# A change to a kernel

A Trainium2 kernel in Tile for eight cores. Each change is traced through the code before it is run; then its result is given, and at the end why.

## The inputs

From the reference program:

~~~python
kernel_name = 'mk_adj_preln_d4_adj_r2_39b4b2'
~~~

The reference program's inputs, by name, type and shape, before any split over the cores:

~~~text
x: bfloat16 [2048, 256]
adj: bfloat16 [2048, 2048]
L0_gnn_Wks: bfloat16 [8, 256, 64]
L0_gnn_Wqs: bfloat16 [8, 256, 64]
L0_gnn_Wvs: bfloat16 [8, 256, 64]
L0_gnn_Wo: bfloat16 [8, 64, 256]
L1_gnn_W: bfloat16 [256, 256]
L1_gnn_b: bfloat16 [256]
L2_gnn_W1: bfloat16 [128, 256]
L2_gnn_b1: bfloat16 [128]
L2_gnn_W2: bfloat16 [256, 128]
L2_gnn_b2: bfloat16 [256]
L3_gnn_W_node: bfloat16 [256, 256]
L3_gnn_b_node: bfloat16 [256]
L3_gnn_K: bfloat16 [4, 256, 256]
L3_gnn_A_self: bfloat16 [4, 256]
L3_gnn_A_neigh: bfloat16 [4, 256]
~~~

## The kernel

This version passes the check below. Lines that stand in the diff are not repeated here, as marked.

~~~python
import math
import concourse.bass as bass
import concourse.tile as tile
from concourse import mybir
BF = mybir.dt.bfloat16
F32 = mybir.dt.float32
ALU = mybir.AluOpType
ACTF = mybir.ActivationFunctionType
GROUPS = [list(range(8))]
EPS = 1e-5
def input_shard_spec():
    eight = ("core_a", "core_b", "hbm")
    return {"x": (eight, None), "adj": (eight, None)}
# ... lines 14 to 20 stand in the diff
        tc.psum_pool(name="ps_s", bufs=2) as ps_s,
# ... lines 22 to 42 stand in the diff
        nc.sync.dma_start(out=w1l[:], in_=ins["L1_gnn_W"].rearrange("(t p) o -> p t o", p=128))
        b1l = cp.tile([1, 256], BF, name="b1l")
        nc.sync.dma_start(out=b1l[:], in_=ins["L1_gnn_b"][None, :])
        w2a = cp.tile([128, 256], BF, name="w2a")
        nc.sync.dma_start(out=w2a[:], in_=ins["L2_gnn_W1"][:, :])
        b2a = cp.tile([128, 1], BF, name="b2a")
        nc.sync.dma_start(out=b2a[:], in_=ins["L2_gnn_b1"][:, None])
        w2b = cp.tile([128, 2, 128], BF, name="w2b")
        nc.sync.dma_start(out=w2b[:], in_=ins["L2_gnn_W2"].rearrange("(t p) k -> p t k", p=128))
        b2b = cp.tile([1, 256], BF, name="b2b")
        nc.sync.dma_start(out=b2b[:], in_=ins["L2_gnn_b2"][None, :])
        wn = cp.tile([128, 2, 256], BF, name="wn")
        nc.sync.dma_start(out=wn[:], in_=ins["L3_gnn_W_node"].rearrange("(t p) o -> p t o", p=128))
        bn = cp.tile([128, 2], BF, name="bn")
        nc.sync.dma_start(out=bn[:], in_=ins["L3_gnn_b_node"].rearrange("(t p) -> p t", p=128), allow_slow_non_contiguous=True)
        k3 = cp.tile([128, 4, 2, 256], BF, name="k3")
# ... lines 59 to 336 stand in the diff
~~~

## The check

Each version is built for the chip and then run in the instruction-level simulator with its race detector on. The run must end, and the outputs must be finite and agree with the reference within bounds. A version can fail by a data race, a semaphore race, a deadlock, NaN or inf, wrong values, a read of memory that it has not written, or a refusal by the build. The simulator fills memory that was never written with NaN and refuses most reads of bytes that still belong to an earlier tile. Tile gives a tile its slot at its first write; tiles of one tag take their slots in the order in which the code first writes them, while other ready work may be reordered; a deadlock over slots is found when the kernel is built.

## Change 1, to the kernel above

~~~diff
--- before.py
+++ after.py
@@ -14,7 +14,8 @@
 def kernel(tc: tile.TileContext, ins: dict, outs: list) -> None:
     nc = tc.nc
     x, adj, out = ins["x"], ins["adj"], outs[0]
-    pid = nc.partition_id()
+    pid = nc.vector.partition_id()
+    E = mybir.EngineType
     with (
         tc.sbuf_pool(name="const", bufs=1) as cp,
         tc.sbuf_pool(name="work", bufs=3) as wp,
@@ -22,21 +23,25 @@
         tc.psum_pool(name="ps_o", bufs=2) as ps_o,
         tc.psum_pool(name="ps_p", bufs=1) as ps_p,
         tc.psum_pool(name="ps_x", bufs=1) as ps_x,
+        tc.manual_schedule(engines={E.PE, E.Activation, E.DVE, E.Pool, E.SP}),
     ):
         nc.scalar.preload_act_table_set("natural_log_exp_and_others")
         xo = cp.tile([128, 2, 256], BF, name="xo")
         nc.sync.dma_start(out=xo[:], in_=x.rearrange("(t p) f -> p t f", p=128))
         wk = cp.tile([128, 2, 8, 64], BF, name="wk")
-        wv = cp.tile([128, 8, 2, 64], BF, name="wv")
-        wqr = cp.tile([128, 8, 2, 64], BF, name="wqr")
+        wv = cp.tile([128, 2, 8, 64], BF, name="wv")
         wq = cp.tile([128, 2, 8, 64], BF, name="wq")
-        for t in range(2):
-            nc.scalar.dma_start(out=wk[:, t], in_=ins["L0_gnn_Wks"].rearrange("h (p t) k -> t p h k", t=2)[t])
-        nc.sync.dma_start(out=wv[:], in_=ins["L0_gnn_Wvs"].rearrange("h (p t) k -> p h t k", t=2))
-        nc.scalar.dma_start(out=wqr[:], in_=ins["L0_gnn_Wqs"].rearrange("h (p t) k -> p h t k", t=2))
-        an = [cp.tile([128, 2048], BF, name=f"an{t}") for t in range(2)]
-        for t in range(2):
-            nc.sync.dma_start(out=an[t][:], in_=adj[t * 128:(t + 1) * 128, :])
+        def load_w(w, name, h0, h1):
+            for t in range(2):
+                nc.sync.dma_start(out=w[:, t, h0:h1, :], in_=ins[name][h0:h1, t * 128:(t + 1) * 128, :].rearrange("h p k -> p h k"))
+        load_w(wk, "L0_gnn_Wks", 0, 2)
+        load_w(wq, "L0_gnn_Wqs", 0, 2)
+        load_w(wv, "L0_gnn_Wvs", 0, 2)
+        an = cp.tile([128, 2, 2048], BF, name="an")
+        nc.sync.dma_start(out=an[:], in_=adj.rearrange("(t p) j -> p t j", p=128))
+        load_w(wk, "L0_gnn_Wks", 2, 8)
+        load_w(wv, "L0_gnn_Wvs", 2, 8)
+        load_w(wq, "L0_gnn_Wqs", 2, 8)
         wo = cp.tile([128, 4, 256], BF, name="wo")
         nc.sync.dma_start(out=wo[:], in_=ins["L0_gnn_Wo"].rearrange("h k o -> (h k) o").rearrange("(g p) o -> p g o", p=128))
         w1l = cp.tile([128, 2, 256], BF, name="w1l")
@@ -59,278 +64,376 @@
         nc.sync.dma_start(out=k3[:], in_=ins["L3_gnn_K"].rearrange("h (t p) f -> p h t f", p=128))
         idf = cp.tile([128, 128], F32, name="idf")
         ident = cp.tile([128, 128], BF, name="ident")
+        idx = cp.tile([128, 128], BF, name="idx")
+        ones = cp.tile([128, 128], BF, name="ones")
+        epst = cp.tile([128, 1], F32, name="epst")
         nc.vector.memset(idf[:], 1.0)
         nc.gpsimd.affine_select(out=idf[:], in_=idf[:], pattern=[[-1, 128]], compare_op=ALU.is_equal, fill=0.0, base=0, channel_multiplier=1)
-        nc.vector.tensor_copy(ident[:], idf[:])
-        epst = cp.tile([128, 1], F32, name="epst")
         nc.vector.memset(epst[:], EPS)
-        ones = cp.tile([128, 128], BF, name="ones")
         nc.vector.memset(ones[:], 1.0)
-        eye2 = cp.tile([128, 2, 256], BF, name="eye2")
-        nc.vector.memset(eye2[:], 0.0)
-        for t in range(2):
-            nc.vector.tensor_scalar(eye2[:, t, t * 128:(t + 1) * 128], idf[:], math.exp(0.01), None, ALU.mult)
-        qbd = cp.tile([128, 4, 512], BF, name="qbd")
-        nc.gpsimd.memset(qbd[:], 0.0)
-        for t in range(2):
-            nc.gpsimd.tensor_copy(wq[:, t], wqr[:, :, t, :])
+        qbd = [cp.tile([128, 512], BF, name=f"qbd{g}") for g in range(4)]
         myk = [cp.tile([128, 256], BF, name=f"myk{g}") for g in range(4)]
-        myv = [cp.tile([128, 2, 2, 65], BF, name=f"myv{g}") for g in range(4)]
-        for g in range(4):
-            nc.gpsimd.memset(myv[g][:, :, :, 64:65], 1.0)
+        myv = cp.tile([128, 4, 2, 2, 65], BF, name="myv")
+        nc.gpsimd.memset(myv[:, :, :, :, 64:65], 1.0)
+        nc.gpsimd.memset(qbd[0][:], 0.0)
         evk = [cp.tile([128, 8, 256], BF, name=f"evk{g}") for g in range(4)]
         evv = [cp.tile([128, 8, 2, 2, 65], BF, name=f"evv{g}") for g in range(4)]
-        def rstd(var, n, tag):
-            lv = wp.tile([128, n], F32, tag=f"lv{tag}", name=f"lv{tag}")
-            rs = wp.tile([128, n], F32, tag=f"rs{tag}", name=f"rs{tag}")
-            nc.scalar.activation(lv[:], var, ACTF.Ln, bias=epst[:])
-            nc.scalar.activation(rs[:], lv[:], ACTF.Exp, scale=-0.5)
-            return rs
-        def ln_relu(t, src, dst, factor=None):
-            st = wp.tile([128, 6], F32, tag=f"st{t}", name=f"st{t}")
-            mv = wp.tile([128, 2], F32, tag=f"mv{t}", name=f"mv{t}")
-            nc.vector.bn_stats(st[:], src)
-            nc.vector.bn_aggr(mv[:], st[:])
-            rs = rstd(mv[:, 1:2], 1, f"{t}")
-            rl = wp.tile([128, 256], BF if src.dtype == BF else F32, tag=f"rl{t}", name=f"rl{t}")
-            nc.vector.tensor_scalar(rl[:], src, mv[:, 0:1], 0.0, ALU.subtract, ALU.max)
-            if factor is None:
-                nc.vector.tensor_scalar(dst, rl[:], rs[:], None, ALU.mult)
-            else:
-                nc.vector.tensor_scalar(dst, rl[:], rs[:], factor, ALU.mult, ALU.mult)
+        def layernorm_relu(before, src, dst, factor=None, between=lambda: None):
+            st = [wp.tile([128, 6], F32, tag=f"st{t}", name=f"st{t}") for t in range(2)]
+            mv = [wp.tile([128, 2], F32, tag=f"mv{t}", name=f"mv{t}") for t in range(2)]
+            lv = [wp.tile([128, 1], F32, tag=f"lv{t}", name=f"lv{t}") for t in range(2)]
+            rs = [wp.tile([128, 1], F32, tag=f"rs{t}", name=f"rs{t}") for t in range(2)]
+            rl = [wp.tile([128, 256], src(0).dtype, tag=f"rl{t}", name=f"rl{t}") for t in range(2)]
+            def stats(t):
+                nc.vector.bn_stats(st[t][:], src(t))
+            def aggr(t):
+                nc.vector.bn_aggr(mv[t][:], st[t][:])
+                nc.scalar.activation(lv[t][:], mv[t][:, 1:2], ACTF.Ln, bias=epst[:])
+                nc.scalar.activation(rs[t][:], lv[t][:], ACTF.Exp, scale=-0.5)
+            def center(t):
+                nc.vector.tensor_scalar(rl[t][:], src(t), mv[t][:, 0:1], 0.0, ALU.subtract, ALU.max)
+            def scale(t):
+                if factor is None:
+                    nc.vector.tensor_scalar(dst(t), rl[t][:], rs[t][:], None, ALU.mult)
+                else:
+                    nc.vector.tensor_scalar(dst(t), rl[t][:], rs[t][:], factor(t), ALU.mult, ALU.mult)
+            before(0)
+            stats(0)
+            aggr(0)
+            before(1)
+            center(0)
+            stats(1)
+            scale(0)
+            between()
+            aggr(1)
+            center(1)
+            scale(1)
         hno = cp.tile([128, 2, 256], BF, name="hno")
-        for t in range(2):
-            ln_relu(t, xo[:, t, :], hno[:, t, :])
+        hto = cp.tile([128, 2, 256], BF, name="hto")
+        layernorm_relu(lambda t: nc.vector.tensor_copy(ident[:], idf[:]) if t else None, lambda t: xo[:, t, :], lambda t: hno[:, t, :])
         pt = ps_x.tile([128, 2, 256], BF, tag="x", name="pt")
         for t in range(2):
             for f in range(2):
-                nc.tensor.transpose(pt[:, f, t * 128:(t + 1) * 128], hno[:, t, f:256:2], ident[:])
-        hto = cp.tile([128, 2, 256], BF, name="hto")
-        nc.vector.tensor_copy(hto[:], pt[:])
-        def project_k(g, pool, tag):
-            pk = pool.tile([128, 256], F32, tag=tag, name="pk")
+                nc.tensor.transpose(pt[:, f, t * 128:(t + 1) * 128], hno[:, t, f * 128:(f + 1) * 128], ident[:])
+        nc.vector.tensor_copy(hto[:, 0, :], pt[:, 0, :])
+        nc.scalar.copy(hto[:, 1, :], pt[:, 1, :])
+        def project_k(g):
+            pk = ps_p.tile([128, 256], F32, tag="p", name="pk")
             for f in range(2):
                 nc.tensor.matmul(pk[:], lhsT=wk[:, f, 2 * g:2 * g + 2, :], rhs=hto[:, f, :], start=f == 0, stop=f == 1)
             nc.vector.tensor_copy(myk[g][:], pk[:])
-        project_k(0, ps_p, "p")
-        for t in range(2):
-            pv = ps_o.tile([128, 4, 2, 64], F32, tag="o", name="pv")
-            for f in range(2):
-                nc.tensor.matmul(pv[:], lhsT=hto[:, f, t * 128:(t + 1) * 128], rhs=wv[:, :, f, :], start=f == 0, stop=f == 1)
-            for g in range(4):
-                nc.scalar.copy(myv[g][:, t, :, 0:64], pv[:, g])
-        for g in range(1, 4):
-            project_k(g, ps_p, "p")
-        for g in range(4):
+        def project_q(g, copy):
             pq = ps_x.tile([128, 256], F32, tag="x", name="pq")
             for f in range(2):
                 nc.tensor.matmul(pq[:], lhsT=wq[:, f, 2 * g:2 * g + 2, :], rhs=hto[:, f, :], start=f == 0, stop=f == 1)
-            nc.vector.tensor_copy(qbd[0:64, g, 0:256], pq[0:64, :])
-            nc.vector.tensor_copy(qbd[64:128, g, 256:512], pq[64:128, :])
-        with tc.collective(replica_groups=GROUPS, shared_outs=[e[:] for e in evk + evv], sems=8) as cc:
-            incs = []
-            for g in range(4):
-                incs.append(cc.remote_dma_broadcast_einops(evk[g][:], myk[g][:], remote_sem=cc.sems[2 * g], repeat="R p f -> S p R f"))
-                incs.append(cc.remote_dma_broadcast_einops(
-                    evv[g][:].rearrange("p r t h k -> p r (t h k)"), myv[g][:].rearrange("p t h k -> p (t h k)"),
-                    remote_sem=cc.sems[2 * g + 1], repeat="R p f -> S p R f"))
-            for g in range(4):
-                cc.wait_inc(cc.sems[2 * g], incs[2 * g], acquire=[evk[g][:]])
-                cc.wait_inc(cc.sems[2 * g + 1], incs[2 * g + 1], acquire=[evv[g][:]])
+            copy(qbd[g][0:64, 0:256], pq[0:64, :])
+            copy(qbd[g][64:128, 256:512], pq[64:128, :])
+        def project_v(g0, g1, copy):
+            for t in range(2):
+                pv = ps_o.tile([128, g1 - g0, 2, 64], F32, tag="o", name="pv")
+                for f in range(2):
+                    nc.tensor.matmul(pv[:], lhsT=hto[:, f, t * 128:(t + 1) * 128], rhs=wv[:, f, 2 * g0:2 * g1, :], start=f == 0, stop=f == 1)
+                copy(myv[:, g0:g1, t, :, 0:64], pv[:])
         at = cp.tile([128, 16, 256], BF, name="at")
-        am = cp.tile([128, 16, 256], BF, name="am")
-        for c in range(4):
-            pa = ps_s.tile([128, 4, 256], BF, tag="s", name="pa")
+        am = [cp.tile([128, 4, 256], BF, name=f"am{c}") for c in range(4)]
+        anb = [cp.tile([128, 128], BF, name=f"anb{t}") for t in range(2)]
+        def self_loops():
+            nc.vector.tensor_scalar(idx[:], idf[:], math.exp(0.01), None, ALU.mult)
+            for t in range(2):
+                blk = an[:, t, bass.ds(pid * 256 + t * 128, 128)]
+                nc.vector.tensor_copy(anb[t][:], blk)
+                nc.vector.tensor_tensor(blk, anb[t][:], idx[:], ALU.max)
+        def adj_t(c, pool, tag, copy):
+            pa = pool.tile([128, 4, 256], BF, tag=tag, name="pa")
             for j in range(4):
                 for t in range(2):
-                    nc.tensor.transpose(pa[:, j, t * 128:(t + 1) * 128], an[t][:, (c * 4 + j) * 128:(c * 4 + j + 1) * 128], ident[:])
-            nc.vector.tensor_copy(am[:, c * 4:c * 4 + 4, :], pa[:])
-            nc.gpsimd.tensor_copy(at[:, c * 4:c * 4 + 4, :], am[:, c * 4:c * 4 + 4, :])
-        nc.vector.tensor_tensor(am[:, bass.ds(pid * 2, 2), :], am[:, bass.ds(pid * 2, 2), :], eye2[:], ALU.max)
+                    nc.tensor.transpose(pa[:, j, t * 128:(t + 1) * 128], an[:, t, (c * 4 + j) * 128:(c * 4 + j + 1) * 128], ident[:])
+            copy(am[c][:], pa[:])
+            nc.gpsimd.tensor_copy(at[:, c * 4:c * 4 + 4, :], am[c][:])
+        def own_block():
+            pa = ps_p.tile([128, 2, 128], BF, tag="p", name="pb")
+            for t in range(2):
+                nc.tensor.transpose(pa[:, t, :], anb[t][:], ident[:])
+            for t in range(2):
+                nc.vector.tensor_copy(at[:, bass.ds(pid * 2 + t, 1), t * 128:(t + 1) * 128], pa[:, t:t + 1, :])
         dg = cp.tile([128, 2], F32, name="dg")
         cpart = cp.tile([128, 16], BF, name="cpart")
         ri = cp.tile([128, 2], F32, name="ri")
         ide = cp.tile([128, 2], F32, name="ide")
         z = cp.tile([128, 2], F32, name="z")
+        zb = cp.tile([128, 256], BF, name="zb")
         a3 = cp.tile([128, 16, 256], BF, name="a3")
         bb1 = cp.tile([128, 256], F32, name="bb1")
         w12 = cp.tile([128, 2, 256], BF, name="w12")
         b12 = cp.tile([128, 256], F32, name="b12")
+        wnt = cp.tile([128, 2, 256], BF, name="wnt")
         w3 = cp.tile([128, 2, 256], BF, name="w3")
         b3 = cp.tile([128, 256], F32, name="b3")
-        def degrees():
-            pd = ps_p.tile([128, 18], F32, tag="p", name="pd")
+        rsm = cp.tile([128, 2], F32, name="rsm")
+        rnz = cp.tile([128, 2], F32, name="rnz")
+        de = cp.tile([128, 2], F32, name="de")
+        zd = cp.tile([128, 2, 128], BF, name="zd")
+        w2bt = cp.tile([128, 256], BF, name="w2bt")
+        b2r = cp.tile([128, 128], BF, name="b2r")
+        bnr = cp.tile([128, 2, 128], BF, name="bnr")
+        def degrees1():
+            pd = ps_p.tile([128, 2], F32, tag="p", name="pd")
             for t in range(2):
                 for m in range(16):
                     nc.tensor.matmul(pd[:, t:t + 1], lhsT=at[:, m, t * 128:(t + 1) * 128], rhs=ones[:, 0:1], start=m == 0, stop=m == 15, skip_group_check=True)
-            for m in range(16):
-                for t in range(2):
-                    nc.tensor.matmul(pd[:, 2 + m:3 + m], lhsT=an[t][:, m * 128:(m + 1) * 128], rhs=ones[:, 0:1], start=t == 0, stop=t == 1, skip_group_check=True)
-            nc.vector.tensor_copy(dg[:], pd[:, 0:2])
-            nc.vector.tensor_copy(cpart[:], pd[:, 2:18])
-            rsum = cp.tile([128, 2], F32, name="rsum")
-            nc.vector.tensor_scalar(rsum[:], dg[:], 1.0, None, ALU.add)
-            rnz = cp.tile([128, 2], F32, name="rnz")
-            nc.vector.tensor_scalar(rnz[:], rsum[:], 0.0, None, ALU.not_equal)
-            rsm = cp.tile([128, 2], F32, name="rsm")
-            nc.vector.tensor_scalar(rsm[:], rsum[:], 1e-30, None, ALU.max)
+            nc.vector.tensor_copy(dg[:], pd[:])
+        def degrees2():
+            nc.vector.tensor_scalar(rnz[:], dg[:], 1.0, 0.0, ALU.add, ALU.not_equal)
+            nc.vector.tensor_scalar(rsm[:], dg[:], 1.0, 1e-30, ALU.add, ALU.max)
             nc.gpsimd.memset(ri[:], -0.5)
             nc.gpsimd.tensor_tensor(ri[:], rsm[:], ri[:], ALU.pow)
-            nc.vector.tensor_tensor(ri[:], ri[:], rnz[:], ALU.mult)
             nc.vector.tensor_scalar(z[:], dg[:], 0.0, None, ALU.is_equal)
-            de = cp.tile([128, 2], F32, name="de")
             nc.vector.scalar_tensor_tensor(de[:], z[:], 2048.0, dg[:], ALU.mult, ALU.add)
             nc.vector.reciprocal(ide[:], de[:])
-            zd = cp.tile([128, 2, 128], BF, name="zd")
+        def degrees3():
             pz = ps_p.tile([128, 2, 128], F32, tag="p", name="pz")
             for t in range(2):
                 nc.vector.tensor_scalar(zd[:, t, :], ident[:], z[:, t:t + 1], None, ALU.mult)
                 nc.tensor.matmul(pz[:, t, :], lhsT=ones[:], rhs=zd[:, t, :], start=True, stop=True)
-            zb = cp.tile([128, 256], BF, name="zb")
             nc.vector.tensor_copy(zb[:], pz[:].rearrange("p t i -> p (t i)"))
+            nc.vector.tensor_tensor(ri[:], ri[:], rnz[:], ALU.mult)
             for m in range(0, 16, 2):
                 nc.gpsimd.tensor_tensor(a3[:, m:m + 2, :], at[:, m:m + 2, :], zb[:].unsqueeze(1).to_broadcast([128, 2, 256]), ALU.add)
-        def weights12():
-            pb = ps_p.tile([128, 256], F32, tag="p", name="pb")
+        def column_sums():
+            nc.vector.tensor_reduce(cpart[:], at[:], mybir.AxisListType.X, ALU.add)
+        def weights1():
+            pb = ps_p.tile([128, 256], F32, tag="p", name="pb1")
             nc.tensor.matmul(pb[:], lhsT=ones[0:1, :], rhs=b1l[:], start=True, stop=True)
             nc.vector.tensor_copy(bb1[:], pb[:])
+        def weights2a():
             pw = ps_p.tile([128, 256], BF, tag="p", name="pw")
             for t in range(2):
                 nc.tensor.transpose(pw[:, t * 128:(t + 1) * 128], w2b[:, t, :], ident[:])
-            w2bt = cp.tile([128, 256], BF, name="w2bt")
             nc.vector.tensor_copy(w2bt[:], pw[:])
+        def weights2b():
+            pw2 = ps_p.tile([128, 2, 256], F32, tag="p", name="pw2")
             for f in range(2):
-                pw2 = ps_p.tile([128, 256], F32, tag="p", name="pw2")
-                nc.tensor.matmul(pw2[:], lhsT=w2a[:, f * 128:(f + 1) * 128], rhs=w2bt[:], start=True, stop=True)
-                nc.vector.tensor_copy(w12[:, f, :], pw2[:])
-            b2r = cp.tile([128, 128], BF, name="b2r")
+                nc.tensor.matmul(pw2[:, f, :], lhsT=w2a[:, f * 128:(f + 1) * 128], rhs=w2bt[:], start=True, stop=True)
+            nc.vector.tensor_copy(w12[:], pw2[:])
+        def weights2c():
             nc.vector.tensor_copy(b2r[:], b2a[:].to_broadcast([128, 128]))
             pb2 = ps_p.tile([128, 256], F32, tag="p", name="pb2")
             nc.tensor.matmul(pb2[:], lhsT=b2r[:], rhs=w2bt[:], start=True, stop=False)
             nc.tensor.matmul(pb2[:], lhsT=ones[0:1, :], rhs=b2b[:], start=False, stop=True)
             nc.vector.tensor_copy(b12[:], pb2[:])
-        def weights3():
+        def weights3a():
             pwn = ps_p.tile([128, 2, 256], BF, tag="p", name="pwn")
             for t in range(2):
                 for f in range(2):
                     nc.tensor.transpose(pwn[:, f, t * 128:(t + 1) * 128], wn[:, t, f * 128:(f + 1) * 128], ident[:])
-            wnt = cp.tile([128, 2, 256], BF, name="wnt")
             nc.vector.tensor_copy(wnt[:], pwn[:])
-            for a in range(2):
-                pw3 = ps_p.tile([128, 256], F32, tag="p", name="pw3")
-                for h in range(4):
-                    for d in range(2):
-                        nc.tensor.matmul(pw3[:], lhsT=wnt[:, d, a * 128:(a + 1) * 128], rhs=k3[:, h, d, :], start=h + d == 0, stop=h == 3 and d == 1)
-                nc.vector.tensor_scalar(w3[:, a, :], pw3[:], 0.25, None, ALU.mult)
-            bnr = cp.tile([128, 2, 128], BF, name="bnr")
             nc.vector.tensor_copy(bnr[:], bn[:].unsqueeze(2).to_broadcast([128, 2, 128]))
+        def weights3b(a):
+            pw3 = ps_p.tile([128, 256], F32, tag="p", name="pw3")
+            for h in range(4):
+                for d in range(2):
+                    nc.tensor.matmul(pw3[:], lhsT=wnt[:, d, a * 128:(a + 1) * 128], rhs=k3[:, h, d, :], start=h + d == 0, stop=h == 3 and d == 1)
+            nc.vector.tensor_scalar(w3[:, a, :], pw3[:], 0.25, None, ALU.mult)
+        def weights3c():
             pb3 = ps_p.tile([128, 256], F32, tag="p", name="pb3")
             for h in range(4):
                 for d in range(2):
                     nc.tensor.matmul(pb3[:], lhsT=bnr[:, d, :], rhs=k3[:, h, d, :], start=h + d == 0, stop=h == 3 and d == 1)
             nc.vector.tensor_scalar(b3[:], pb3[:], 0.25, None, ALU.mult)
-        px = ps_x.tile([128, 2, 256], F32, tag="x", name="px0")
-        for g in range(4):
-            po = ps_o.tile([128, 2, 2, 65], F32, tag="o", name="po")
-            for c in range(8):
-                s = ps_s.tile([128, 2, 512], F32, tag="s", name="s")
-                for i in range(2):
-                    nc.tensor.matmul(s[:, i, :], lhsT=evk[g][:, c, i * 128:(i + 1) * 128], rhs=qbd[:, g, :], start=True, stop=True)
-                e = wp.tile([128, 2, 2, 256], BF, tag="e", name="e", bufs=4)
-                nc.scalar.activation(e[:].rearrange("p m h q -> p m (h q)"), s[:], ACTF.Exp, scale=0.125)
-                nc.vector.tensor_tensor(e[:], e[:], am[:, 2 * c:2 * c + 2, :].unsqueeze(2).to_broadcast([128, 2, 2, 256]), ALU.mult)
-                for i in range(2):
-                    for t in range(2):
-                        for hh in range(2):
-                            nc.tensor.matmul(
-                                po[:, t, hh, :], lhsT=e[:, i, hh, t * 128:(t + 1) * 128], rhs=evv[g][:, c, i, hh, :],
-                                start=c + i + t + hh == 0, stop=c == 7 and i == 1, skip_group_check=True)
+        st_e, st_s, st_po = {}, {}, {}
+        x1 = cp.tile([128, 2, 256], F32, name="x1")
+        px = {}
+        def scores(k):
+            g, c = divmod(k, 8)
+            s = st_s[k] = ps_s.tile([128, 2, 512], F32, tag="s", name="s")
+            for i in range(2):
+                nc.tensor.matmul(s[:, i, :], lhsT=evk[g][:, c, i * 128:(i + 1) * 128], rhs=qbd[g][:], start=True, stop=True)
+        def expo(k):
+            e = st_e[k] = wp.tile([128, 2, 2, 256], BF, tag="e", name="e", bufs=6)
+            nc.scalar.activation(e[:].rearrange("p m h q -> p m (h q)"), st_s.pop(k)[:], ACTF.Exp, scale=0.125)
+        def mask(k):
+            g, c = divmod(k, 8)
+            e = st_e[k]
+            nc.vector.tensor_tensor(e[:], e[:], am[c // 2][:, 2 * (c % 2):2 * (c % 2) + 2, :].unsqueeze(2).to_broadcast([128, 2, 2, 256]), ALU.mult)
+        def values(k):
+            g, c = divmod(k, 8)
+            if c == 0:
+                st_po[g] = ps_o.tile([128, 2, 2, 65], F32, tag="o", name="po")
+            po, e = st_po[g], st_e.pop(k)
+            for i in range(2):
+                for t in range(2):
+                    for hh in range(2):
+                        nc.tensor.matmul(
+                            po[:, t, hh, :], lhsT=e[:, i, hh, t * 128:(t + 1) * 128], rhs=evv[g][:, c, i, hh, :],
+                            start=c + i + t + hh == 0, stop=c == 7 and i == 1, skip_group_check=True)
+        st_on = {}
+        def normalize(g):
+            po = st_po.pop(g)
             rec = wp.tile([128, 2, 2], F32, tag="rec", name="rec")
-            on = wp.tile([128, 2, 2, 64], BF, tag="on", name="on")
+            on = st_on[g] = wp.tile([128, 2, 2, 64], BF, tag="on", name="on")
             nc.vector.reciprocal(rec[:], po[:, :, :, 64])
             nc.vector.tensor_tensor(on[:], po[:, :, :, 0:64], rec[:].unsqueeze(3).to_broadcast([128, 2, 2, 64]), ALU.mult)
+        def project_o(g):
+            on = st_on.pop(g)
             pt = ps_p.tile([128, 2, 128], BF, tag="p", name="pot")
             ot = wp.tile([128, 2, 128], BF, tag="ot", name="ot")
             for t in range(2):
                 nc.tensor.transpose(pt[:, t, :], on[:, t].rearrange("p a b -> p (a b)"), ident[:])
             nc.vector.tensor_copy(ot[:], pt[:])
-            for t in range(2):
-                nc.tensor.matmul(px[:, t, :], lhsT=ot[:, t, :], rhs=wo[:, g, :], start=g + t == 0, stop=g == 3, skip_group_check=True)
             if g == 0:
-                degrees()
-            elif g == 1:
-                weights12()
-        x1 = cp.tile([128, 2, 256], F32, name="x1")
-        for t in range(2):
-            nc.vector.tensor_tensor(x1[:, t, :], px[:, t, :], xo[:, t, :], ALU.add)
+                px[0] = ps_x.tile([128, 2, 256], F32, tag="x", name="px0")
+            for t in range(2):
+                nc.tensor.matmul(px[0][:, t, :], lhsT=ot[:, t, :], rhs=wo[:, g, :], start=g + t == 0, stop=g == 3, skip_group_check=True)
+        project_k(0)
+        project_q(0, nc.scalar.copy)
+        project_v(0, 1, nc.scalar.copy)
+        cc0 = tc.collective(replica_groups=GROUPS, shared_outs=[e[:] for e in evk + evv], sems=8)
+        cc = cc0.__enter__()
+        incs = {}
+        def send_k(g):
+            incs[2 * g] = cc.remote_dma_broadcast_einops(evk[g][:], myk[g][:], remote_sem=cc.sems[2 * g], repeat="R p f -> S p R f")
+        def send_v(g):
+            incs[2 * g + 1] = cc.remote_dma_broadcast_einops(
+                evv[g][:].rearrange("p r t h k -> p r (t h k)"), myv[:, g].rearrange("p t h k -> p (t h k)"),
+                remote_sem=cc.sems[2 * g + 1], repeat="R p f -> S p R f")
+        send_k(0)
+        send_v(0)
+        for g in range(1, 4):
+            nc.gpsimd.memset(qbd[g][:], 0.0)
+        self_loops()
+        adj_t(0, ps_s, "s", nc.vector.tensor_copy)
+        project_k(1)
+        adj_t(1, ps_s, "s", nc.scalar.copy)
+        project_v(1, 4, nc.vector.tensor_copy)
+        send_k(1)
+        send_v(1)
+        project_q(1, nc.scalar.copy)
+        project_k(2)
+        project_k(3)
+        send_k(2)
+        send_v(2)
+        send_k(3)
+        send_v(3)
+        for g in range(4):
+            cc.wait_inc(cc.sems[2 * g], incs[2 * g], acquire=[evk[g][:]])
+            cc.wait_inc(cc.sems[2 * g + 1], incs[2 * g + 1], acquire=[evv[g][:]])
+        cc0.__exit__(None, None, None)
+        side = {
+            0: lambda: adj_t(2, ps_p, "p", nc.vector.tensor_copy),
+            1: lambda: adj_t(3, ps_p, "p", nc.vector.tensor_copy),
+            4: lambda: project_q(2, nc.vector.tensor_copy),
+            6: lambda: project_q(3, nc.vector.tensor_copy),
+            7: own_block,
+            12: degrees1, 13: degrees2, 14: degrees3, 15: weights1, 18: weights2a, 19: weights2b, 20: weights2c,
+            21: column_sums, 23: weights3a, 24: lambda: weights3b(0), 26: lambda: weights3b(1), 28: weights3c,
+        }
+        scores(0)
+        scores(1)
+        for k in range(32):
+            expo(k)
+            if k + 2 < 32:
+                scores(k + 2)
+            mask(k)
+            if k >= 1:
+                values(k - 1)
+            if k % 8 == 0 and k:
+                normalize(k // 8 - 1)
+            if k % 8 == 2 and k > 8:
+                project_o(k // 8 - 1)
+            if k in side:
+                side[k]()
+        values(31)
+        normalize(3)
+        project_o(3)
         W = [265, 256, 256]
         ev = [[cp.tile([128, 8, W[l]], BF, name=f"ev{l}{t}") for t in range(2)] for l in range(3)]
         mine = [[cp.tile([128, W[l]], BF, name=f"mine{l}{t}") for t in range(2)] for l in range(3)]
+        fin = [cp.tile([128, 8, 256], BF, name=f"fin{t}") for t in range(2)]
         for t in range(2):
             nc.gpsimd.tensor_copy(mine[0][t][:, 256:257], ri[:, t:t + 1])
             nc.gpsimd.tensor_copy(mine[0][t][:, 257:265], cpart[:, t * 8:t * 8 + 8])
-        xc = x1
-        for l in range(3):
-            for t in range(2):
-                ln_relu(t, xc[:, t, :], mine[l][t][:, 0:256], ri[:, t:t + 1] if l == 1 else None)
-            with tc.collective(replica_groups=GROUPS, shared_outs=[ev[l][0][:], ev[l][1][:]], sems=2) as cc:
-                incs = [cc.remote_dma_broadcast_einops(ev[l][t][:], mine[l][t][:], remote_sem=cc.sems[t], repeat="R p f -> S p R f") for t in range(2)]
+        call = cp.tile([128, 16], F32, name="call")
+        icd = cp.tile([128, 2], F32, name="icd")
+        rdc = cp.tile([128, 2], F32, name="rdc")
+        ci = cp.tile([128, 2], F32, name="ci")
+        def before0(t):
+            nc.vector.tensor_tensor(x1[:, t, :], px[0][:, t, :], xo[:, t, :], ALU.add)
+        before, xc = before0, x1
+        for l in range(4):
+            last = l == 3
+            dst = fin if last else ev[l]
+            with tc.collective(replica_groups=GROUPS, shared_outs=[d[:] for d in dst], sems=2) as cc:
+                incs = []
+                def send(t, src):
+                    incs.append(cc.remote_dma_broadcast_einops(dst[t][:], src, remote_sem=cc.sems[t], repeat="R p f -> S p R f"))
+                if last:
+                    for t in range(2):
+                        before(t)
+                        send(t, xc[:, t, :])
+                else:
+                    layernorm_relu(
+                        before, lambda t: xc[:, t, :], lambda t: mine[l][t][:, 0:256],
+                        (lambda t: ri[:, t:t + 1]) if l == 1 else None, lambda: send(0, mine[l][0][:]))
+                    send(1, mine[l][1][:])
                 for t in range(2):
-                    cc.wait_inc(cc.sems[t], incs[t], acquire=[ev[l][t][:]])
+                    cc.wait_inc(cc.sems[t], incs[t], acquire=[dst[t][:]])
+            if last:
+                break
             am_l = a3 if l == 2 else at
+            pf = [ps_s.tile([128, 2, 128], F32, tag="s", name="pf") for i in range(2)]
+            xb = cp.tile([128, 2, 256], F32, name=f"xb{l}")
+            xn = cp.tile([128, 2, 256], BF if l == 2 else F32, name=f"xn{l}")
             if l == 1:
-                weights3()
-            pf = [ps_s.tile([128, 256], F32, tag="s", name="pf") for f in range(2)]
-            for t in range(2):
+                for i in range(2):
+                    for f in range(2):
+                        nc.tensor.matmul(pf[i][:, f, :], lhsT=mine[l][i][:, f * 128:(f + 1) * 128], rhs=ident[:], start=f == 0, stop=False, skip_group_check=True)
+                    nc.vector.scalar_tensor_tensor(xb[:, i, :], b12[:], ci[:, i:i + 1], xc[:, i, :], ALU.mult, ALU.add)
+            def aggregate(t, i):
                 for f in range(2):
-                    if l == 1:
-                        nc.tensor.matmul(
-                            pf[f][:, t * 128:(t + 1) * 128], lhsT=mine[l][t][:, f * 128:(f + 1) * 128], rhs=ident[:],
-                            start=t == 0, stop=False, skip_group_check=True)
                     for r in range(8):
                         nc.tensor.matmul(
-                            pf[f][:], lhsT=ev[l][t][:, r, f * 128:(f + 1) * 128], rhs=am_l[:, 2 * r + t, :],
-                            start=t + r == 0 and l != 1, stop=t == 1 and r == 7, skip_group_check=True)
-            ah = wp.tile([128, 2, 256], BF, tag="ah", name="ah")
-            nc.vector.tensor_copy(ah[:, 0, :], pf[0][:])
-            nc.scalar.copy(ah[:, 1, :], pf[1][:])
-            xb = cp.tile([128, 2, 256], F32, name=f"xb{l}")
+                            pf[i][:, f, :], lhsT=ev[l][t][:, r, f * 128:(f + 1) * 128], rhs=am_l[:, 2 * r + t, i * 128:(i + 1) * 128],
+                            start=t + f + r == 0 and l != 1, stop=t == 1 and r == 7, skip_group_check=True)
+            ah = [wp.tile([128, 2, 128], BF, tag=f"ah{i}", name="ah") for i in range(2)]
+            py = {}
+            def evacuate(i):
+                nc.vector.tensor_copy(ah[i][:, 0, :], pf[i][:, 0, :])
+                nc.scalar.copy(ah[i][:, 1, :], pf[i][:, 1, :])
+            w = (w1l, w12, w3)[l]
+            def project(i):
+                py[i] = ps_o.tile([128, 256], F32, tag="o", name="py")
+                for f in range(2):
+                    nc.tensor.matmul(py[i][:], lhsT=ah[i][:, f, :], rhs=w[:, f, :], start=f == 0, stop=f == 1)
+            aggregate(0, 0)
+            aggregate(0, 1)
             if l == 0:
-                icd = cp.tile([128, 2], F32, name="icd")
-                call = cp.tile([128, 16], F32, name="call")
                 for h in range(2):
                     nc.vector.tensor_reduce(call[:, h * 8:h * 8 + 8], ev[l][h][:, :, 257:265].rearrange("p r c -> p c r"), mybir.AxisListType.X, ALU.add)
                 nc.vector.reciprocal(icd[:], call[:, bass.ds(pid * 2, 2)])
-                rdc = cp.tile([128, 2], F32, name="rdc")
                 nc.vector.tensor_tensor(rdc[:], dg[:], icd[:], ALU.mult)
+                for i in range(2):
+                    nc.vector.scalar_tensor_tensor(xb[:, i, :], bb1[:], rdc[:, i:i + 1], xc[:, i, :], ALU.mult, ALU.add)
+            aggregate(1, 0)
+            evacuate(0)
+            aggregate(1, 1)
+            project(0)
+            evacuate(1)
+            project(1)
+            if l == 0:
                 pc = ps_p.tile([128, 2], F32, tag="p", name="pc")
                 for t in range(2):
                     for m in range(16):
                         nc.tensor.matmul(pc[:, t:t + 1], lhsT=at[:, m, t * 128:(t + 1) * 128], rhs=ev[l][m % 2][:, m // 2, 256:257], start=m == 0, stop=m == 15, skip_group_check=True)
-                ci = cp.tile([128, 2], F32, name="ci")
-                nc.vector.tensor_tensor(ci[:], pc[:], ri[:], ALU.add)
-                nc.vector.tensor_tensor(ci[:], ci[:], ri[:], ALU.mult)
-            w = (w1l, w12, w3)[l]
-            xn = cp.tile([128, 2, 256], BF if l == 2 else F32, name=f"xn{l}")
-            for t in range(2):
-                if l == 0:
-                    nc.vector.scalar_tensor_tensor(xb[:, t, :], bb1[:], rdc[:, t:t + 1], xc[:, t, :], ALU.mult, ALU.add)
-                elif l == 1:
-                    nc.vector.scalar_tensor_tensor(xb[:, t, :], b12[:], ci[:, t:t + 1], xc[:, t, :], ALU.mult, ALU.add)
-                py = ps_o.tile([128, 256], F32, tag="o", name="py")
-                for f in range(2):
-                    nc.tensor.matmul(py[:], lhsT=ah[:, f, t * 128:(t + 1) * 128], rhs=w[:, f, :], start=f == 0, stop=f == 1)
+            def before_next(t, l=l, py=py, xb=xb, xc=xc, xn=xn):
                 if l < 2:
-                    nc.vector.scalar_tensor_tensor(xn[:, t, :], py[:], (icd, ri)[l][:, t:t + 1], xb[:, t, :], ALU.mult, ALU.add)
+                    nc.vector.scalar_tensor_tensor(xn[:, t, :], py[t][:], (icd, ri)[l][:, t:t + 1], xb[:, t, :], ALU.mult, ALU.add)
                 else:
-                    nc.vector.scalar_tensor_tensor(xb[:, t, :], py[:], ide[:, t:t + 1], b3[:], ALU.mult, ALU.add)
+                    nc.vector.scalar_tensor_tensor(xb[:, t, :], py[t][:], ide[:, t:t + 1], b3[:], ALU.mult, ALU.add)
                     nc.vector.scalar_tensor_tensor(xn[:, t, :], xb[:, t, :], 0.0, xc[:, t, :], ALU.max, ALU.add)
-            xc = xn
-        fin = [cp.tile([128, 8, 256], BF, name=f"fin{t}") for t in range(2)]
+                if l == 0 and t == 1:
+                    nc.vector.tensor_tensor(ci[:], pc[:], ri[:], ALU.add)
+                    nc.vector.tensor_tensor(ci[:], ci[:], ri[:], ALU.mult)
+            before, xc = before_next, xn
         outr = out.rearrange("(r t p) f -> t p r f", p=128, t=2)
-        with tc.collective(replica_groups=GROUPS, shared_outs=[fin[0][:], fin[1][:]], sems=2) as cc:
-            incs = [cc.remote_dma_broadcast_einops(fin[t][:], xc[:, t, :], remote_sem=cc.sems[t], repeat="R p f -> S p R f") for t in range(2)]
-            for t in range(2):
-                cc.wait_inc(cc.sems[t], incs[t], acquire=[fin[t][:]])
         for t in range(2):
             nc.sync.dma_start(out=outr[t], in_=fin[t][:])
~~~

### Trace

1. Hunks in order.
 - Head: `pid = nc.vector.partition_id()`, `E`.
 - Context: `tc.manual_schedule(...)` over PE, Activation, DVE, Pool and SP. `wv`/`wq` become `[128, 2, 8, 64]` and `wqr` goes. Loads are in `(t p)` order and head ranges 0:2 and 2:8. `an` becomes one tile.
 - Body: `eye2` goes; `idx`, `anb`, `own_block` arrive; `qbd` and `am` split by four; `myv` is one tile. `cpart` now comes from `tensor_reduce`. Weight folding is cut into pieces placed by `side`. Attention is a loop over 32 `k`. The first collective is opened by hand, with compute inside it.
 - Layers: `pf`, `ah`, `py` go by row half `i`; the final gather becomes `l == 3`.

2. Weight order. `load_w` puts `ins[name][h, t*128+p, k]` at `w[p, t, h, k]`. The transposes now take `hno[:, t, f * 128:(f + 1) * 128]`, so `hto[p, f, :]` is feature f*128+p. Previously both sides used p*2+t. Both sides moved together, for `wk`, `wq` and `wv` alike. Heads 0:2 and 2:8 cover all eight. Does `project_k(0)` read heads not yet loaded? It reads 0:2, written by the first call. Closed by the slice `2 * g:2 * g + 2`.

3. Self loops. Local row t*128+p has global column pid*256+t*128+p. `blk = an[:, t, bass.ds(pid * 256 + t * 128, 128)]` is therefore the diagonal block. `anb[t]` keeps the raw copy before `blk` is raised to `max(anb, idx)`. `idx` is `exp(0.01)` in BF16, the rounding that `eye2` had. `am[c]` is transposed from the raised `an`, as the mask needs. `at` must be raw: `copy(am[c])` on Pool fills it, then `own_block` overwrites `at[:, pid*2+t, t*128:...]` with the transpose of `anb[t]`. Chunk pid*2+t is the diagonal one. For pid=7, t=1 the column is 1920 and the chunk 15, both in range.

4. Is `at` read before `own_block`? The calls run: `adj_t(0)`, `adj_t(1)` before the loop, `adj_t(2)` at k=0, `adj_t(3)` at k=1, `own_block` at k=7, `degrees1` at k=12, `degrees3` at 14, `column_sums` at 21. Every reader of `at` follows, and the Pool copies precede the dynamic write in code. All dynamic slices (`blk`, `at`, `call`) are on Vector, where `pid` lives. Closed.

5. Mask indices. `am[c // 2][:, 2 * (c % 2):...+2]`: c=0 gives chunks 0,1; c=5 gives `am[2]` entries 2,3, chunks 10,11; c=7 gives 14,15. `am[2]` is first read by `mask(4)` and written at k=0; `am[3]` is read by `mask(6)` and written at k=1. Closed.

6. `qbd`. `qbd[0]` is zeroed before `project_q(0)`; 1 to 3 after the first sends and before `project_q(1)`. `scores(8)` is issued at k=6, `scores(16)` at 14 after `project_q(2)` at 4, `scores(24)` at 22 after `project_q(3)` at 6. The off-diagonal halves come from the memsets. Closed.

7. PSUM space. `ps_s`: `[128,2,512]` F32 is 4096 bytes, two banks, two slots: four. `ps_o` two, `ps_p` one, `ps_x` one: eight. The new `pw2` `[128,2,256]` F32 is 2048 bytes, and `pa` in `ps_p`, 4*256 BF, is 2048. `pv` with three groups is 1536. It fits exactly.

8. Slot deadlock under fixed order.
 - `ps_x`: `pt`, `pq` 0 to 3 (last at k=6), then `px[0]` first written in `project_o(0)` at k=10. Every `pq` is copied in its own function.
 - `ps_p`: each tile is evacuated before the next starts; at k=10 `pot`, at 12 `pd`, at 14 `pz`.
 - `ps_o`: `po` 0 opens at k=1, `po` 1 at k=9, after `normalize(0)` at k=8.
 - `ps_s`: `scores(2)` follows `expo(0)`. At k=29 the last `scores(31)` follows `expo(29)`.
 - `e` has six slots, and `values(k-1)` frees them within two trips.
 No cycle appears.

9. Pool order and peers. Sends for g=0 need `myk[0]`, `qbd`-free work and `myv[:, 0]`. The later sends need `project_k(1..3)` and `project_v(1, 4)`, none of which reads `evk` or `evv`. The eight `wait_inc` calls follow all eight sends, so no core waits for these arrivals before sending. `sems[2*g]` and `sems[2*g+1]` are separate per transfer. `send_v(0)` reads bytes of `myv[:, 0]`; `project_v(1, 4)` writes `myv[:, 1:4]`, disjoint. The ones column is set before all sends.

10. Accumulation in `pf`. For l=0 and 2, `start=t + f + r == 0` happens once per bank. The Trainium skill on PSUM says such a first matmul clears the bits of the whole bank, so f=1's first write overwrites. For l=1 the identity matmul starts at f=0 only, and `l != 1` stops a second start. Each `pf[i]` has its own two-bank slot, so interleaving i=0 and i=1 does not clear across. `aggregate(1, 0)` finishes before `evacuate(0)`. `pz` and `pw2` hold single-matmul groups only; cleared bits leave data intact.

11. Two engines in one bank: `hto` halves and `evacuate(i)` read one tile from Vector and Scalar. The Trainium skill on PSUM warns that even two reads collide there. Both are accesses within one Tile tensor, and Tile serializes same-bank pairs of two engines. Closed.

12. Layer algebra. `py[i]` uses `ah[i][:, f, :]`, rows of half i. `before_next` writes `xn[:, t]` before `stats(t)` reads it; its defaults bind `l`, `py`, `xb`, `xc`, `xn`. `ci` is formed at l=0, t=1 from `pc`, and read at l=1 after the collective. `pc` keeps its `ps_p` slot, and nothing follows it there. At l=0 `xb` uses `rdc`, formed just before. For l=2 `xb` is written in `before_next` before use. `b12`, `w12` are ready at k=20, `w3` and `b3` at 28.

13. Sends in layers. `send(0, mine[l][0][:])` runs as `between()`, after `scale(0)`; for l=0 columns 256:265 were written by Pool copies of `ri` and `cpart` beforehand. `send(1, ...)` follows `scale(1)`, so `incs` is in order t=0, 1. At l=3 `xc` is the BF `xn`, sent after `before(t)`. `fin` is waited on before the output DMAs.

14. `nc.vector.tensor_reduce(cpart[:], at[:], X, ALU.add)`: shape [128,16,256] to [128,16], partition j in chunk m, summed over 256 local rows. That is the earlier matmul's sum over an's rows. Does the BF16 output trip the builder's low-precision check? The other `tensor_reduce` writes F32 `call`, so no printed line shows a BF16 sum accepted, and no exemption is printed either. The Trainium skill says Vector computes in FP32 internally, and the earlier path also rounded to BF in `cpart`, so the values match. Whether the builder refuses this form stays open and is the main risk.

15. Degrees: `(dg + 1) != 0` and `max(dg + 1, 1e-30)` equal the former two-step forms. `ri` is multiplied by `rnz` in `degrees3`, before `mine[0]` is filled. Closed.

16. Weighing. Indices, slots, groups and waits close. The riskiest new access is the raw-diagonal rewrite of `at`, closed by `7: own_block` ahead of `12: degrees1`. The residual is the BF16 reduction under the build's check, which no printed line decides; a refusal would come first, at build. A pass is forecast, with that reservation.

Verdict before the run: it passes the check (chance of passing: 63 in 100).

### Result

The version was refused by the build.

~~~text
ValueError: Not accumulating in float32! This might be a precision bug. Fix or silence `with nc.allow_low_precision(reason=...):`
~~~

## Trying a fix

Step 14 names this fault. The only printed sum with a BF output is `nc.vector.tensor_reduce(cpart[:], at[:], mybir.AxisListType.X, ALU.add)`: `cpart` is declared BF, hence "Not accumulating in float32". `call` is already F32. Declaring `cpart` F32 supplies the missing precision; its later Pool copy rounds.

~~~diff
--- before.py
+++ after.py
@@ -158,5 +158,5 @@
                 nc.vector.tensor_copy(at[:, bass.ds(pid * 2 + t, 1), t * 128:(t + 1) * 128], pa[:, t:t + 1, :])
         dg = cp.tile([128, 2], F32, name="dg")
-        cpart = cp.tile([128, 16], BF, name="cpart")
+        cpart = cp.tile([128, 16], F32, name="cpart")
         ri = cp.tile([128, 2], F32, name="ri")
         ide = cp.tile([128, 2], F32, name="ide")
~~~

The reduction now writes F32. The only readers of `cpart` are the two Pool copies into `mine[0][t][:, 257:265]`, which round to BF exactly as the neighbouring copies of the F32 `ri` do, so the sent values keep their rounding. The tile grows from 32 to 64 bytes per partition. The remaining risk is a fault the refusal hid: slot order under the manual schedule, or an ordering fault in the first collective. A pass is the likelier outcome. Chance of passing: 72 in 100.

The patched version passed the check.

The run confirms that an F32 `cpart` is accepted and that nothing behind the refusal fails the check; the patched version was not run on a chip. The patch cures the fault for the check and keeps the Vector reduction, at the price of a larger tile. The cause's "only printed sum with a BF output" is true of reductions alone: `a3`, also BF, is filled on Pool by an elementwise `ALU.add`.

## Why change 1 failed

The rule that decides is the builder's own, as its message shows: an add-reduction by `tensor_reduce` has to write float32, unless low precision is explicitly allowed. It judges the declared output, whatever the engine holds internally.

Before the change `cpart` was BF too, but `nc.vector.tensor_copy(cpart[:], pd[:, 2:18])` filled it from sums that the matmuls had accumulated in F32 PSUM. A copy that rounds is no accumulation. The change made the Vector instruction the accumulator and kept the tile's dtype.

On a chip. The build refuses this version, so no program exists and nothing reaches a chip.

The trace in hindsight. Step 14 found the line and asked the right question, then left it open, and step 16 forecast a pass. Step 14's numerical arguments settle only the values. Neither bears on a check of the instruction's declared output, and the earlier rounding was in a `tensor_copy`, not in an add-reduction.

The printed text showed the risk but, as step 16 says, did not decide it: no `allow_low_precision` surrounds the call, and the check lists a refusal by the build without saying what the build refuses.

Step 1's "`wv`/`wq` become `[128, 2, 8, 64]`" is wrong for `wq`, which had that shape before: its line is unchanged in the diff. Only `wv` changes shape. This has no part in the refusal.

To carry over. When a change replaces PSUM matmul sums plus a rounding copy by a Vector add-reduction, check the dtype of the reduction's output tile: the build refused a BF16 one here without an explicit low-precision allowance, whatever the engine's internal precision.
